# A change to a kernel

A Trainium2 kernel in raw Bass. Each change is traced through the code before it is run; then its result is given, and at the end why.

## The inputs

From the reference program:

~~~python
kernel_name = 'mk_recurrent_d1_jaxref_r4_57a778'
~~~

The reference program's inputs, by name, type and shape:

~~~text
L0_attn_x: float32 [16, 512, 256]
L0_attn_ln0_w: float32 [256]
L0_attn_ln0_b: float32 [256]
L0_attn_ln1_w: float32 [256]
L0_attn_ln1_b: float32 [256]
L0_attn_ln2_w: float32 [256]
L0_attn_ln2_b: float32 [256]
L0_attn_time_decay: float32 [256]
L0_attn_time_first: float32 [256]
L0_attn_tmk: float32 [256]
L0_attn_tmv: float32 [256]
L0_attn_tmr: float32 [256]
L0_attn_Wk: float32 [256, 256]
L0_attn_Wv: float32 [256, 256]
L0_attn_Wr: float32 [256, 256]
L0_attn_Wo: float32 [256, 256]
L0_attn_cmk: float32 [256]
L0_attn_cmr: float32 [256]
L0_attn_Wfk: float32 [1024, 256]
L0_attn_Wfr: float32 [256, 256]
L0_attn_Wfv: float32 [256, 1024]
L0_ffn_Wg: float32 [256, 8]
L0_ffn_W1: float32 [8, 256, 512]
L0_ffn_W2: float32 [8, 512, 256]
~~~

## The kernel

This version passes the check below. Parts that the changes do not touch are left out, as marked.

~~~python
from contextlib import ExitStack
import concourse.bass as bass
from concourse import mybir
F32 = mybir.dt.float32
I32 = mybir.dt.int32
F32R = mybir.dt.float32r
ALU = mybir.AluOpType
ACT = mybir.ActivationFunctionType
AX_X = mybir.AxisListType.X
ds = bass.ds
P = 128
ROUTER_ROUNDS = 3
BIT_ROUND = 4
SELECT_ROUND = BIT_ROUND + 7
# ... lines 15 to 21 stand in the diff
        self.eng, self.sem, self.per_run, self.run, self.waited = eng, sem, per_run, run, waited
        self.k = 0
    def then(self, ins):
        ins.then_inc(self.sem, 1)
        self.k += 1
        return self.k
    def wait(self, k=None):
        self.eng.wait_ge(self.sem, self.run * self.per_run + (self.k if k is None else k))
        if not isinstance(self.run, int):
            self.eng.sem_inc(self.waited)
    def end(self):
        assert self.k == self.per_run, (self.k, self.per_run)
def rwkv_times_moe(nc, x, xT, vec, ln0_w, ln0_b, WkT, WvT, WrT, WoT, WfkT, WfrT, WfvT, Wg, W1, W2,
                   consts, tile_iota, token_ids, pad_rows, sorted_list, xs_rows, out):
    T, C = x.shape
    SEQ = 512
    NB = T // SEQ
    CH = C // P
    J = SEQ // P
# ... lines 41 to 43 left out
    E, _, F = W1.shape
# ... lines 45 to 47 left out
    NT = sorted_list.shape[0] // P
    NCH = NTILE // J
    LT = NTILE // (NB - LIST_ROUND)
    assert CH == 2 and J == 4 and E * NCH == P and NT >= NTILE + E - 1 and NT % RING == 0
    assert NB == 4 * (ROUTER_ROUNDS + 1) and BIT_ROUND == ROUTER_ROUNDS + 1 and NTILE % LT == 0
    with ExitStack() as ctx:
# ... lines 54 to 57 left out
        s_ring = sb("s_ring", [P, 4 * J * C])
# ... lines 59 to 63 left out
        w0_bc = sb("w0_bc", [P, C])
        b0_bc = sb("b0_bc", [P, C])
        cst = sb("cst", [P, 5, P])
        ident, esum, eprefix, prefix, ones = (cst[:, i, :] for i in range(5))
        stats0 = sb("stats0", [P, NTILE, 2])
# ... lines 69 to 77 left out
        mv1 = sb("mv1", [P, J, 2])
# ... lines 79 to 84 left out
        mix_hi, mix_lo = (sb(n, [P, CH, SEQ], F32R) for n in ("mix_hi", "mix_lo"))
# ... lines 86 to 89 left out
        def part(n):
            at[0] += n
            assert at[0] <= ARENA
            return arena[:, at[0] - n:at[0]]
        first_dead = at[0]
        mixA = part(3 * CH * SEQ).rearrange("p (m c t) -> p m c t", m=3, c=CH)
        kvs = part(3 * CH * SEQ).rearrange("p (m c t) -> p m c t", m=3, c=CH)
        E1 = part(CH * SEQ).rearrange("p (c t) -> p c t", c=CH)
        E2 = part(CH * SEQ).rearrange("p (c t) -> p c t", c=CH)
# ... lines 99 to 112 stand in the diff
        wk, wv, wr, wo, wfr = (part(CH * C).rearrange("p (k n) -> p k n", k=CH) for _ in range(5))
        wfk = kf2.rearrange("p h t -> p (h t)")[:, 0:CH * HID].rearrange("p (k n) -> p k n", k=CH)
        wfv = part(HC * C).rearrange("p (k n) -> p k n", k=HC)
        DESK = 10240
        desk = sb("desk", [P, DESK])
        xa = [desk[:, i * 1024:(i + 1) * 1024].rearrange("p (j c) -> p j c", j=J) for i in range(2)]
        xta = [desk[:, 2048 + i * 1024:3072 + i * 1024].rearrange("p (k t) -> p k t", k=CH) for i in range(2)]
        ra = 4096
# ... lines 121 to 126 left out
        logits, probs, work, pexp, selT, oneT, win, mask8 = (routing() for _ in range(8))
# ... lines 128 to 145 left out
        rows = ring(2 * C, RING)
        xn_t = ring(C, 2)
        xnT = [a.rearrange("p (k t) -> p k t", k=CH) for a in ring(C, 2)]
        w1_t = [a.rearrange("p (k f) -> p k f", k=CH) for a in ring(CH * F, 2)]
        hT_t = [a.rearrange("p (f t) -> p f t", f=FK) for a in ring(F, 2)]
        th_t = ring(C, 2)
        out_t = ring(C, RING)
        list_sb = sb("list_sb", [P, NT, 4], I32)
        row_idx = [sb(f"row_idx{i}", [P, 1], I32) for i in range(RING)]
        s_idx = sb("s_idx", [P, RING], I32)
        out_idx = [sb(f"out_idx{i}", [P, 1], I32) for i in range(RING)]
        info_t = [sb(f"info_t{i}", [P, 4]) for i in range(RING)]
        psT = ctx.enter_context(nc.psum_tensor("psT", [P, 2, 512], F32))
        psM = ctx.enter_context(nc.psum_tensor("psM", [P, 3, 512], F32))
        psKV = ctx.enter_context(nc.psum_tensor("psKV", [P, 2, 512], F32))
        psR = ctx.enter_context(nc.psum_tensor("psR", [P, 512], F32))
        names = """waited params_in ident_in consts_in xa_in0 xa_in1 xta_in0 xta_in1 weights_in proj_w_in wg_in halved
# ... lines 163 to 169 stand in the diff
        kf_done relu_done sq_done fr_done sigf_done kv_done s_done s_mult rstd1_step rstd2_step
        rows_zeroed idx_ready s_idx_ready info_ready xn_done turned mlp_in_ready h_done gelu_done y_done tanh_done
        combine_step combined""".split()
        names += [f"{n}{i}" for n in ("gathered", "s_gathered") for i in range(RING)] + [f"rows_out{i}" for i in range(RING)]
        S = {n: sem(n) for n in names}
        def tile_row(b):
            return s_ring[:, ds((b & 3) * (J * C), J * C)]
        def wait_run(eng, s, value):
# ... lines 178 to 183 stand in the diff
        y_ps = [psM[:, 2, 0:C], psR[:, 0:C]]
        def steps(eng, step, first=-3):
            for t in range(first, RING):
                step(t, t % RING, t // RING)
            with eng.Fori(1, NT // RING - 1) as g:
                for i in range(RING):
                    step(RING * g + i, i, g)
            for t in range(NT - RING, NT):
# ... lines 192 to 194 left out
        def _(sp):
            def load_tokens(n):
                if n >= 2:
                    sp.wait_ge(S["a_stats"], n - 1)
                sp.dma_start(xa[n % 2], xrows[:, n * J:(n + 1) * J, :]).then_inc(S[f"xa_in{n % 2}"], 16)
            def load_channels(n):
                if n >= 2:
                    sp.wait_ge(S["logits_done"], n - 1)
                sp.dma_start(xta[n % 2], xT_k[:, :, n * SEQ:(n + 1) * SEQ]).then_inc(S[f"xta_in{n % 2}"], 16)
            def load_weights(ready, *pairs):
                for w_sb, w_dram in pairs:
                    sp.dma_start(w_sb, w_dram.rearrange("(k p) n -> p k n", p=P)).then_inc(S[ready], 16)
            def load_x(b):
                sp.dma_start(x_in, xrows[:, ds(b * J, J), :]).then_inc(S["x_in"], 16)
            def copy_x(b):
                sp.dma_start(xs_store[:, ds(b * J, J), 0:C], xrows[:, ds(b * J, J), :]).then_inc(S["x_out"], 16)
            def x_free(b):
                wait_run(sp, S["embedded"], b)
            def store_s(b):
                wait_run(sp, S["s_done"], b + 1)
                sp.dma_start(xs_store[:, ds(b * J, J), C:2 * C],
                             tile_row(b).rearrange("p (j c) -> p j c", j=J)).then_inc(S["s_out"], 16)
            load_tokens(0)
            sp.dma_start(x_in, xrows[:, 0:J, :]).then_inc(S["x_in"], 16)
            load_tokens(1)
            sp.dma_start(cst[:], consts[:, 0:5 * P].rearrange("p (i q) -> p i q", i=5)).then_inc(S["ident_in"], 16)
            sp.dma_start(wg_sb.rearrange("p (k e) -> p k e", k=CH),
                         Wg.rearrange("(k p) e -> p k e", p=P)).then_inc(S["wg_in"], 16)
            sp.dma_start(vecs[:], vec.rearrange("(c p) n -> p c n", p=P)).then_inc(S["params_in"], 16)
            sp.dma_start(w0_bc[:], ln0_w.partition_broadcast(P)).then_inc(S["params_in"], 16)
            sp.dma_start(b0_bc[:], ln0_b.partition_broadcast(P)).then_inc(S["params_in"], 16)
# ... lines 226 to 231 left out
            load_weights("weights_in", (wo, WoT), (wfv, WfvT), (wfk, WfkT), (wfr, WfrT))
            sp.dma_start(erev, consts[:, 5 * P:5 * P + E]).then_inc(S["consts_in"], 16)
            sp.dma_start(iota_sb[0:1, :], tile_iota).then_inc(S["consts_in"], 16)
            sp.dma_start(ids_sb, token_ids).then_inc(S["consts_in"], 16)
            sp.dma_start(sorted_list, pad_rows).then_inc(S["pads_out"], 16)
            x_free(1)
            load_x(1)
            for n in (4, 5):
# ... lines 240 to 260 stand in the diff
                             W2[e].rearrange("(k p) f -> p k f", p=P)).then_inc(S["w2_in"], 16)
            store_s(NB - 3)
            for b in range(NB - 5, NB):
                copy_x(b)
            sp.wait_ge(S["list_scattered"], 16 * NTILE)
            sp.dma_start(list_sb[:].rearrange("p n w -> p (n w)"),
                         sorted_list.rearrange("(p n) w -> p (n w)", p=P)).then_inc(S["list_in"], 16)
            sp.wait_ge(S["att_done"], CH * NB)
            for e in range(E):
                sp.dma_start(w1_sb.rearrange("p (e k f) -> p e k f", e=E, k=CH)[:, e],
                             W1[e].rearrange("(k p) f -> p k f", p=P)).then_inc(S["w1_in"], 16)
            store_s(NB - 2)
            store_s(NB - 1)
        @block.gpsimd
        def _(pool):
            pool.memset(minus_half[:], -0.5).then_inc(S["pool_const"], 1)
            pool.wait_ge(S["pool_const"], 1)
            mv = mvA.rearrange("p (n s) -> p n s", s=2)
            sv = small.rearrange("p (k n) -> p k n", n=NTILE)
            def norm_scales(g, first, last):
                st = Steps(pool, S["pow_ready"], 8, g, S["waited"])
                n = slice(first * J, (last + 1) * J)
                mean, var, half = mv[:, n, 0], mv[:, n, 1], minus_half[:, n]
# ... lines 284 to 303 left out
            def add_to_list(b, half):
                wait_run(pool, S["list_cur"], b - (LIST_ROUND - 1))
                if isinstance(b, int) and b == LIST_ROUND:
# ... lines 307 to 309 left out
                                            info_cur[:, j, :], None).then_inc(S["list_scattered"], 16)
            def rstd(b, stats, mv, lnw, cf, step, ready):
                st = Steps(pool, S[step], 2, b, S["waited"])
                wait_run(pool, S[stats], b + 1)
                pool.tensor_scalar(lnw[:, 0], mv[:, :, 1], EPS, 1.0, ALU.add, ALU.mult)
                st.then(pool.tensor_scalar(lnw[:, 1], mv[:, :, 0], -1.0, 0.0, ALU.mult, ALU.add))
                st.wait()
                st.then(pool.tensor_tensor(cf[:, 0], lnw[:, 0], minus_half[:, 0:J], ALU.pow))
# ... lines 318 to 323 stand in the diff
                rstd(b, "ln2_stats", mv2, lnw2, cf2, "rstd2_step", "cf2_ready")
            def zero_rows():
                pool.wait_ge(S["att_done"], CH * NB)
# ... lines 327 to 342 stand in the diff
            for b in range(ROUTER_ROUNDS):
                round_(b)
                norm_scales(b + 2, 4 * b + 4, 4 * b + 7)
# ... lines 346 to 354 stand in the diff
                                        bass.IndirectOffsetOnAxis(row_idx[i][:, 0:1], axis=0),
                                        bounds_check=T - 1, oob_is_err=False).then_inc(S[f"gathered{i}"], 16)
            def gather_s(t):
                pool.wait_ge(S["s_idx_ready"], 1)
                pool.indirect_dma_start(rows[t][:, C:2 * C], None, xs_rows.rearrange("t (h c) -> (t h) c", h=2),
                                        bass.IndirectOffsetOnAxis(s_idx[:, t:t + 1], axis=0),
                                        bounds_check=2 * T - 1, oob_is_err=False).then_inc(S[f"s_gathered{t}"], 16)
            def scatter(t, i):
# ... lines 363 to 367 left out
            for t in range(RING):
                gather(t, t, slice(0, C), x[:, :])
            pool.wait_ge(S["x_out"], 16 * NB)
            pool.wait_ge(S["s_out"], 16 * NB)
            for t in range(RING):
                gather_s(t)
            with pool.Fori(0, NT // RING - 1) as g:
# ... lines 375 to 382 left out
        def _(act):
            act.wait_ge(S["params_in"], 48)
            act.activation(wneg[:], vecs[:, :, V["decay"]], ACT.Exp).then_inc(S["decay_exp"], 1)
            def norm0(b):
                wait_run(act, S["fetched"], b + 1)
                wait_run(act, S["x_in"], 16 * b + 16)
                for j in range(J):
                    ins = act.activation(x_in[:, j], x_in[:, j], ACT.Identity,
                                         scale=stats_cur[:, j, 0:1], bias=stats_cur[:, j, 1:2])
                ins.then_inc(S["x0_ready"], 1)
            def norm(b, cf, cf_ready, ready):
                wait_run(act, S[cf_ready], b + 1)
                xs = tile_row(b)
                for j in range(J):
                    ins = act.activation(hn[:, j], xs[:, j * C:(j + 1) * C], ACT.Identity,
                                         scale=cf[:, 0, j:j + 1], bias=cf[:, 1, j:j + 1])
                ins.then_inc(S[ready], 1)
            def affine(b, tr_done, w, bias, ready):
                wait_run(act, S[tr_done], b + 1)
                for c in range(CH):
                    act.activation(hT[:, c, 1:SEQ + 1], psT[:, c, :], ACT.Identity,
                                   scale=vecs[:, c, V[w]:V[w] + 1], bias=vecs[:, c, V[bias]:V[bias] + 1]
                                   ).then_inc(S[ready], 1)
            def norm1(b):
                if not (isinstance(b, int) and b < 2):
                    wait_run(act, S["tr2_done"], b - 1)
                norm(b, cf1, "cf1_ready", "hn1_ready")
            def affine1(b):
                if not (isinstance(b, int) and b < 2):
                    wait_run(act, S["mixr2_done"], b - 1)
                affine(b, "tr1_done", "ln1_w", "ln1_b", "h1_ready")
            def norm2(b):
                if not (isinstance(b, int) and b == NB - 1):
                    wait_run(act, S["tr1_done"], b + 2)
                norm(b, cf2, "cf2_ready", "hn2_ready")
            def affine2(b):
                if not (isinstance(b, int) and b == NB - 1):
                    wait_run(act, S["mix1_done"], 2 * b + 4)
                    wait_run(act, S["mixr1_done"], b + 2)
# ... lines 422 to 432 left out
            def exponents(b, c):
                wait_run(act, S["pre_done"], b * CH + (c + 1))
                act.activation(E2[:, c], qb[c], ACT.Relu, bias=wneg[:, c:c + 1]).then_inc(S["relu2_done"], 1)
            def exps(b):
                act.activation(E1, E1, ACT.Exp).then_inc(S["exp_done"], 1)
                wait_run(act, S["relu2_done"], b * CH + CH)
                act.activation(E2, E2, ACT.Exp, scale=-1.0).then_inc(S["exp_done"], 1)
            def logs(b):
                for c in range(CH):
                    wait_run(act, S["state_done"], b * CH + (c + 1))
                    act.activation(lb[c][:, 1:SEQ + 1], lb[c][:, 1:SEQ + 1], ACT.Ln).then_inc(S["log_done"], 1)
            def shares(b):
                for c in range(CH):
                    wait_run(act, S["gap_done"], b * CH + (c + 1))
                    act.activation(E1[:, c], qb[c], ACT.Tanh, scale=-0.5, bias=half_w[:, c:c + 1]
                                   ).then_inc(S["past_done"], 1)
                for c in range(CH):
                    act.activation(E2[:, c], qb[c], ACT.Tanh, scale=-0.5, bias=half_u[:, c:c + 1]
# ... lines 451 to 465 left out
                for u in range(2):
                    act.wait_ge(S["fr_done"], 2 * b + (u + 1))
                    act.activation(sigf[:, u * 512:(u + 1) * 512], psM[:, (HC + u) % 3, :],
                                   ACT.Tanh, scale=0.5).then_inc(S["sigf_done"], 1)
            def relus(b, *chunks):
                for h in chunks:
                    relu(b, h)
            def squares(b, *chunks):
# ... lines 474 to 482 stand in the diff
                        relus(b - 1, h)
                        squares(b - 1, h - 1)
                shares(b)
                if ffn:
                    relus(b - 1, 6, 7)
                    squares(b - 1, 5, 6, 7)
                if softmax:
                    act.wait_ge(S["route_exp_in"], 1)
                    act.activation(probs, logits, ACT.Exp).then_inc(S["route_exp_out"], 1)
                if ahead:
                    norm1(b + 1)
                if ffn:
# ... lines 495 to 502 stand in the diff
                    take_kvr(b + 1, 2, 4)
                affine2(b)
                for c in range(CH):
                    if ahead:
                        take_kvr(b + 1, 4 + c, 5 + c)
                        exponents(b + 1, c)
# ... lines 509 to 514 stand in the diff
            act.wait_ge(S["weights_in"], 16 * 4)
            act.activation(wfk_hi[:], wfk, ACT.Copy).then_inc(S["wfk_hi_done"], 1)
            take_kvr(0, 0, 2)
            norm0(1)
            take_kvr(0, 2, 4)
            exponents(0, 0)
            exponents(0, 1)
            exps(0)
            take_kvr(0, 4, 6)
            round_(0, ffn=False)
            with act.Fori(1, ROUTER_ROUNDS) as b:
                round_(b)
            round_(ROUTER_ROUNDS, softmax=True)
            with act.Fori(BIT_ROUND, NB - 2) as b:
                round_(b)
            round_(NB - 2, further=False)
            round_(NB - 1, ahead=False)
            relus(NB - 1, 0, 1)
            for h in range(2, HC):
                squares(NB - 1, h - 2)
                relus(NB - 1, h)
            sigmoid_fr(NB - 1)
            squares(NB - 1, HC - 2, HC - 1)
            def xn(t, i, g):
                act.wait_ge(S[f"gathered{i}"], g * 16 + 16)
                wait_run(act, S["info_ready"], t + 1)
                if not (isinstance(t, int) and t < 2):
                    wait_run(act, S["turned"], t - 1)
                nf = info_t[i]
                act.activation(xn_t[i % 2], rows[i][:, 0:C], ACT.Identity, scale=nf[:, 2:3], bias=nf[:, 3:4]
# ... lines 545 to 564 left out
            steps(act, step)
        @block.tensor
        def _(pe):
# ... lines 568 to 609 left out
            def turn(b, ready, done):
                wait_run(pe, S[ready], b + 1)
# ... lines 612 to 615 left out
            def turn1(b):
                if not (isinstance(b, int) and b < 2):
                    wait_run(pe, S["h2_ready"], CH * b - CH)
                turn(b, "hn1_ready", "tr1_done")
# ... lines 620 to 622 left out
            def project(b, *ms):
                for m in ms:
# ... lines 625 to 627 left out
                    else:
                        wait_run(pe, S["mixr1_done"], b + 1)
# ... lines 630 to 644 left out
            def project_out(b):
# ... lines 646 to 649 left out
                for j in range(J):
                    for c in range(CH):
                        ins = pe.matmul(psM[:, 1 + j // 2, (j % 2) * C:(j % 2 + 1) * C],
                                        att[:, c, j * P:(j + 1) * P], wo[:, c, :], start=(c == 0), stop=(c == CH - 1))
# ... lines 654 to 678 left out
            def receptance(b):
                wait_run(pe, S["mixr2_done"], b + 1)
                for u in range(2):
                    pe.wait_ge(S["relu_done"], b * HC + (HC + u - 2))
                    for j in (2 * u, 2 * u + 1):
                        for k in range(CH):
                            ins = pe.matmul(psM[:, (HC + u) % 3, (j % 2) * C:(j % 2 + 1) * C],
# ... lines 686 to 688 left out
            def channel_out(b, j):
# ... lines 690 to 693 left out
                for h in range(HC):
                    ins = pe.matmul(psKV[:, j // 2, (j % 2) * C:(j % 2 + 1) * C], kf2[:, h, j * P:(j + 1) * P],
                                    wfv[:, h, :], start=(h == 0), stop=(h == HC - 1))
                ins.then_inc(S["kv_done"], 1)
            def round_(b, extra, ffn=True, ahead=True):
                if ffn:
                    hidden(b - 1, extra, b)
                    receptance(b - 1)
                    channel_out(b - 1, 0)
                else:
                    extra(b, 0)
                if ahead:
                    turn1(b + 1)
                if ffn and ahead:
                    channel_out(b - 1, 1)
                project_out(b)
                if not ahead:
                    channel_out(b - 1, 1)
                extra(b, 1)
                if ahead:
                    project(b + 1, 0, 1)
                extra(b, 2)
                if ffn:
                    channel_out(b - 1, 2)
                turn2(b)
                if ahead:
                    project(b + 1, 2)
                if ffn:
                    channel_out(b - 1, 3)
                extra(b, 3)
# ... lines 724 to 733 left out
            round_(0, router_point, ffn=False)
            with pe.Fori(1, ROUTER_ROUNDS) as b:
                round_(b, router_point)
            round_(ROUTER_ROUNDS, softmax)
            with pe.Fori(BIT_ROUND, SELECT_ROUND) as b:
                round_(b, sum_bit)
            round_(SELECT_ROUND, route)
            with pe.Fori(LIST_ROUND, NB - 1) as b:
                round_(b, nothing)
            round_(NB - 1, nothing, ahead=False)
# ... lines 744 to 763 left out
            def mlp_out(t, i):
                src = expert_at[0:1, t:t + 1] if isinstance(t, int) else expert_at[0:1, ds(t, 1)]
                w = pe.value_load(src, min_val=0, max_val=(E - 1) * FK * C)
# ... lines 767 to 769 left out
                for f in range(FK):
                    ins = pe.matmul(y_ps[i % 2], hT_t[i % 2][:, f, :], w2_sb[:, ds(w + f * C, C)],
# ... lines 772 to 782 left out
            channel_out(NB - 1, 3)
            pe.wait_ge(S["w2_in"], 16 * E)
            pe.wait_ge(S["relu_done"], HC * NB)
            pe.wait_ge(S["sigf_done"], 2 * NB)
            mlp_in(0, 0)
            steps(pe, step, 0)
        @block.vector
        def _(v):
# ... lines 791 to 798 stand in the diff
                v.wait_ge(S["decay_exp"], 1)
                v.tensor_scalar(half_w[:], wneg[:], 0.5, None, ALU.mult)
                v.tensor_scalar(wneg[:], wneg[:], -1.0, None, ALU.mult)
# ... lines 802 to 808 stand in the diff
                v.tensor_tensor(wfk_lo[:], wfk, wfk_hi[:].bitcast(F32), ALU.subtract).then_inc(S["halved"], 1)
                v.wait_ge(S["halved"], 1)
            def router_weights():
                v.wait_ge(S["wg_mean"], 1)
                for k in range(CH):
                    ins = v.scalar_tensor_tensor(wgc[:, k * E:(k + 1) * E], psR[:, 0:E], -1.0 / C,
                                                 wg_sb[:, k * E:(k + 1) * E], ALU.mult, ALU.add)
                ins.then_inc(S["wg_ready"], 1)
# ... lines 817 to 840 left out
            over_e = lambda a: a.rearrange("p (t o) -> p t o", o=1).to_broadcast([P, NTILE, E])
            sm = lambda k: small[:, k * NTILE:(k + 1) * NTILE]
            def scores():
# ... lines 844 to 851 left out
                v.wait_ge(S["pow_ready"], 8 * (ROUTER_ROUNDS + 2))
                R.then(v.tensor_tensor(te(logits), te(logits), info[:, :, 2:3].to_broadcast([P, NTILE, E]), ALU.mult))
# ... lines 854 to 856 left out
                v.tensor_tensor(te(logits), te(logits), over_e(sm(6)), ALU.subtract).then_inc(S["route_exp_in"], 1)
# ... lines 858 to 872 left out
            t_f, bit, cand, kept, cnt = (tiny[:, k:k + 1] for k in range(5))
            def try_bit(b, point):
# ... lines 875 to 880 left out
                else:
                    wait_run(v, S["bit_summed"], (b - BIT_ROUND) * 4 + bits)
                    v.tensor_scalar(bit.bitcast(I32), bit.bitcast(I32), 1, None, ALU.logical_shift_right)
                    st.then(v.scalar_tensor_tensor(kept, psR[:, 0:1], float(CAP), cand, ALU.is_ge, ALU.mult))
                    st.wait()
                    st.then(v.tensor_tensor(t_f, t_f, kept, ALU.max))
# ... lines 887 to 901 left out
            def count_ties():
                v.wait_ge(S["bit_summed"], 30)
                v.wait_ge(S["bit_counted"], 30)
                R.then(v.scalar_tensor_tensor(kept, psR[:, 0:1], float(CAP), cand, ALU.is_ge, ALU.mult))
                R.wait()
                R.then(v.tensor_tensor(t_f, t_f, kept, ALU.max))
# ... lines 908 to 912 left out
                R.then(v.tensor_tensor_scan(win, ones[:, 0:1].to_broadcast([P, SEQ]), work, 0.0, ALU.mult, ALU.add))
            def select():
# ... lines 915 to 917 left out
                R.then(v.tensor_tensor(tiny[:, 8:9], tiny[:, 7:8], psR[:, 1:2], ALU.subtract))
# ... lines 919 to 923 left out
            def choose():
# ... lines 925 to 943 left out
                R.then(v.tensor_tensor(te(work), te(work),
                                       erev.rearrange("p (o e) -> p o e", o=1).to_broadcast([P, NTILE, E]), ALU.mult))
# ... lines 946 to 954 left out
            def place_tokens():
# ... lines 956 to 969 left out
                R.then(v.tensor_tensor(c8(4), c8(3), c8(2), ALU.subtract))
                R.wait()
                R.then(v.tensor_scalar(c8(5), c8(4), float(P), -1.0, ALU.mult, ALU.add))
                R.then(v.tensor_tensor(work, work, logits, ALU.subtract))
                R.wait()
                R.then(v.tensor_tensor(et(work), et(work), c8(5).rearrange("p (e o) -> p e o", o=1).to_broadcast([P, E, NTILE]),
# ... lines 976 to 994 left out
                R.then(v.tensor_tensor(tw3, iota_sb[0:1, :].rearrange("p (n o) -> p n o", o=1).to_broadcast([1, NT, E]),
                                       c8(3)[0:1, :].rearrange("p (o e) -> p o e", o=1).to_broadcast([1, NT, E]), ALU.is_ge))
# ... lines 997 to 1003 left out
            def list_part(b):
                n = b - LIST_ROUND
                if not (isinstance(b, int) and b == LIST_ROUND):
# ... lines 1007 to 1009 left out
                              info[:].rearrange("p t w -> p (t w)")[:, ds(n * (4 * LT), 4 * LT)].bitcast(I32)
                              ).then_inc(S["list_cur"], 1)
            def listing(b, point):
                if point == 0:
                    list_part(b)
            def fetch(b):
                if not (isinstance(b, int) and b == 0):
                    wait_run(v, S["x0_ready"], b)
# ... lines 1018 to 1027 stand in the diff
                    ins = v.bn_aggr(mv[:, j], bnst[:, j])
                ins.then_inc(S[ready], 1)
# ... lines 1030 to 1036 stand in the diff
                for c in range(CH):
                    v.wait_ge(S[ready], CH * b + (c + 1))
                    st.then(v.tensor_tensor(dmix[:, c], hT[:, c, 1:SEQ + 1], hT[:, c, 0:SEQ], ALU.subtract))
                for i, (dst, m, done) in enumerate(outs):
                    for c in range(CH):
                        if i == 0:
                            st.wait(c + 1)
                        ins = v.scalar_tensor_tensor(dst[:, c], dmix[:, c], vecs[:, c, V[m]:V[m] + 1],
                                                     hT[:, c, 0:SEQ], ALU.mult, ALU.add)
# ... lines 1046 to 1050 left out
            def mix1(b):
                if not (isinstance(b, int) and b < 2):
                    wait_run(v, S["mix2_done"], b - 1)
                mix(b, "h1_ready", "mix1_step", [(mixA[:, 0], "tmk", "mix1_done"), (mixA[:, 1], "tmv", "mix1_done"),
                                                 (mixA[:, 2], "tmr", "mixr1_done")])
            def mix2(b):
                mix(b, "h2_ready", "mix2_step", [(kx, "cmk", "mixk_done"), (mixB_r, "cmr", "mixr2_done")])
                for c in range(CH):
                    v.wait_ge(S["mixk_hi"], CH * b + (c + 1))
                    ins = v.tensor_tensor(mix_lo[:, c], kx[:, c], mix_hi[:, c].bitcast(F32), ALU.subtract)
                ins.then_inc(S["mix2_done"], 1)
            def wkv_start(b):
                st = Steps(v, S["wkv_step"], WKV_STEPS, b, S["waited"])
                for c in range(CH):
                    v.wait_ge(S["kvr_ready"], b * (3 * CH) + (c + 1))
                    st.then(v.tensor_tensor_scan(pp[c][:, 1:SEQ + 1], wneg[:, c:c + 1].to_broadcast([P, SEQ]),
                                                 kvs[:, 0, c, :], -1e38, ALU.add, ALU.max))
                for c in range(CH):
                    st.wait(1 + c)
                    st.then(v.tensor_tensor(qb[c], pp[c][:, 0:SEQ], kvs[:, 0, c, :], ALU.subtract))
                for c in range(CH):
                    st.wait(3 + c)
                    v.tensor_scalar(E1[:, c], qb[c], wneg[:, c:c + 1], 0.0, ALU.add, ALU.min).then_inc(S["pre_done"], 1)
            def wkv_state(b):
                v.wait_ge(S["exp_done"], 2 * b + 2)
                for c in range(CH):
                    v.tensor_tensor_scan(lb[c][:, 1:SEQ + 1], E1[:, c], E2[:, c], 0.0, ALU.mult, ALU.add
                                         ).then_inc(S["state_done"], 1)
            def wkv_gap(b):
                for c in range(CH):
                    wait_run(v, S["log_done"], b * CH + (c + 1))
                    v.tensor_tensor(qb[c], qb[c], lb[c][:, 0:SEQ], ALU.add).then_inc(S["gap_done"], 1)
            def wkv_mix(b):
                st = Steps(v, S["wkv_step"], WKV_STEPS, b, S["waited"])
# ... lines 1085 to 1117 stand in the diff
                for c in range(CH):
                    st.wait(sums[c])
                    v.scalar_tensor_tensor(att[:, c], r[:, c], 1.0, E2[:, c], ALU.add, ALU.mult
                                           ).then_inc(S["att_done"], 1)
# ... lines 1122 to 1136 stand in the diff
                else:
                    extra(b, 1)
                wkv_mix(b)
                if not (isinstance(b, int) and b < 2):
                    extra(b, 1)
            def residual1(b):
                st = Steps(v, S["ln2_step"], 1, b, S["waited"])
                v.wait_ge(S["o_done"], b + 1)
                xs = tile_row(b)
                v.tensor_tensor(xs, xs, psM[:, 1:3, :].rearrange("p b n -> p (b n)"), ALU.add).then_inc(S["x2_done"], 1)
                wait_run(v, S["x2_done"], b + 1)
                moments(b, mv2, st, "ln2_stats")
                st.end()
            def gate_out(b):
                v.wait_ge(S["kv_done"], J * b + J)
                v.wait_ge(S["sigf_done"], 2 * b + 2)
                v.scalar_tensor_tensor(sigf, sigf, 1.0, psKV[:].rearrange("p b n -> p (b n)"), ALU.add, ALU.mult
                                       ).then_inc(S["s_mult"], 1)
            def residual2(b):
# ... lines 1156 to 1162 stand in the diff
                    v.wait_ge(S["params_in"], 48)
                v.tensor_tensor(x_in, x_in, over_j(w0_bc), ALU.mult).then_inc(S["scaled0"], 1)
            def embed_shift(b):
                wait_run(v, S["scaled0"], b + 1)
                v.tensor_tensor(tile_row(b).rearrange("p (j c) -> p j c", j=J), x_in, over_j(b0_bc), ALU.add
                                ).then_inc(S["embedded"], 1)
            def index_of(t):
                return list_sb[:, t, 0:1] if isinstance(t, int) else list_sb[:, ds(t, 1), 0:1].rearrange("p n w -> p (n w)")
# ... lines 1171 to 1183 left out
            def round_(b, extra, ffn=True, ahead=True, further=True):
                wkv(b, extra, ahead, further)
                if ahead:
                    mix1(b + 1)
                residual1(b)
                extra(b, 2)
                if ahead:
                    wkv_start(b + 1)
                else:
# ... lines 1193 to 1198 stand in the diff
            fetch(0)
            statistics(1, 1, 0)
            embed_scale(0)
            embed_shift(0)
            moments1(0)
            statistics(2, 0, 1)
            statistics(3, 1, 1)
            decay_parts()
            mix1(0)
            v.wait_ge(S["pow_ready"], 16)
            fetch(1)
            wkv_start(0)
            prepare()
            round_(0, router_point, ffn=False)
            for b in range(1, ROUTER_ROUNDS):
                if b == 2:
                    v.wait_ge(S["pow_ready"], 24)
                round_(b, router_point)
            round_(ROUTER_ROUNDS, softmax)
            with v.Fori(BIT_ROUND, SELECT_ROUND) as b:
                round_(b, try_bit)
            round_(SELECT_ROUND, route)
            round_(LIST_ROUND, route)
            with v.Fori(LIST_ROUND + 1, NB - 2) as b:
                round_(b, listing)
            round_(NB - 2, listing, further=False)
            round_(NB - 1, listing, ahead=False, further=False)
            gate_out(NB - 2)
            residual2(NB - 2)
            def mlp_input(t, i):
# ... lines 1229 to 1234 left out
                v.tensor_copy(xnT[i % 2].rearrange("p k t -> p (k t)"), psT[:, i % 2, 0:C]
                              ).then_inc(S["mlp_in_ready"], 1)
            def combine(t, i, g):
# ... lines 1238 to 1243 left out
                st.then(v.scalar_tensor_tensor(out_t[i], y_ps[i % 2], info_t[i][:, 1:2],
                                               rows[i][:, C:2 * C], ALU.mult, ALU.mult))
# ... lines 1246 to 1248 left out
                v.tensor_tensor(out_t[i], th, rows[i][:, 0:C], ALU.add).then_inc(S["combined"], 1)
# ... lines 1250 to 1267 left out
            steps(v, step, 0)
def kernel(**inputs):
# ... lines 1270 to 1274 left out
    T, C = x.shape
    E = a["L0_ffn_Wg"].shape[1]
    names = dict(ln1_w="ln1_w", ln1_b="ln1_b", ln2_w="ln2_w", ln2_b="ln2_b", decay="time_decay",
                 first="time_first", tmk="tmk", tmv="tmv", tmr="tmr", cmk="cmk", cmr="cmr")
# ... lines 1279 to 1283 left out
    NT = T // P + E
# ... lines 1285 to 1301 left out
    args = [nc.dram_tensor(n, v.shape, mybir.dt.from_np(v.dtype), kind="ExternalInput").ap() for n, v in feeds.items()]
    args.append(nc.dram_tensor("sorted_list", (NT * P, 4), I32, kind="Internal").ap())
    args.append(nc.dram_tensor("xs_rows", (T, 2 * C), F32, kind="Internal").ap())
    args.append(nc.dram_tensor("out_0_dram", (T, C), F32, kind="ExternalOutput").ap())
# ... lines 1306 to 1308 left out
~~~

## The check

Each version is built for the chip and then run in the instruction-level simulator with its race detector on. The run must end, and the outputs must be finite and agree with the reference within bounds. A version can fail by a data race, a semaphore race, a deadlock, NaN or inf, wrong values, a read of memory that it has not written, or a refusal by the build. The simulator fills memory that was never written with NaN and refuses most reads of bytes that still belong to an earlier tile.

## Change 1, to the kernel above

~~~diff
--- before.py
+++ after.py
@@ -15,7 +15,7 @@
 LIST_ROUND = SELECT_ROUND + 1
 RING = 6
 R_PEXP, R_COUNTS, R_SEL, R_ONEHOT, R_KEPT, R_ALL = 9, 13, 18, 30, 31, 54
-WKV_STEPS = 16
+WKV_STEPS = 14
 PARAMS = ["ln1_w", "ln1_b", "ln2_w", "ln2_b", "decay", "first", "tmk", "tmv", "tmr", "cmk", "cmr"]
 class Steps:
     def __init__(self, eng, sem, per_run, run, waited):
@@ -99,14 +99,13 @@
         qb = [part(SEQ) for _ in range(CH)]
         pp = [part(SEQ + 1) for _ in range(CH)]
         lb = [part(SEQ + 1) for _ in range(CH)]
-        yy = [part(SEQ + 1) for _ in range(CH)]
+        x_in = part(J * C).rearrange("p (j c) -> p j c", j=J)
         att = part(CH * SEQ).rearrange("p (c t) -> p c t", c=CH)
         dmix = part(CH * SEQ).rearrange("p (c t) -> p c t", c=CH)
         kx = part(CH * SEQ).rearrange("p (c t) -> p c t", c=CH)
         hT = part(CH * (SEQ + 1)).rearrange("p (c t) -> p c t", c=CH)
         hn = part(J * C).rearrange("p (j c) -> p j c", j=J)
         moe_end = at[0]
-        x_in = part(J * C).rearrange("p (j c) -> p j c", j=J)
         mixB_r = part(CH * SEQ).rearrange("p (c t) -> p c t", c=CH)
         kf2 = part(HC * SEQ).rearrange("p (h t) -> p h t", h=HC)
         sigf = part(J * C)
@@ -163,7 +162,7 @@
         a_step a_stats logits_done logits_kept wg_mean wg_ready decay_exp pool_const columns_set
         var_ready pow_ready bit_step bit_counted bit_summed route_step route_pe route_exp_in route_exp_out
         probs_turned routed pads_out list_cur list_scattered list_in w1_in w2_in
-        x_in x_out s_out fetched x0_ready scaled0 embedded moments_step ln1_stats cf1_ready hn1_ready tr1_done
+        x_in x_out s_out fetched x0_ready scaled0 embedded moments_step moments_begun ln1_stats cf1_ready hn1_ready tr1_done
         h1_ready mix1_step mix1_done mixr1_done proj_done kvr_ready wkv_step pre_done relu2_done exp_done att_done o_done
         state_done log_done gap_done past_done now_done
         x2_done ln2_step ln2_stats cf2_ready hn2_ready tr2_done h2_ready mix2_step mixk_done mixk_hi wfk_hi_done mix2_done mixr2_done
@@ -178,6 +177,7 @@
             eng.wait_ge(s, value)
             if not isinstance(value, int):
                 eng.sem_inc(S["waited"])
+        over_j = lambda a: a[:].rearrange("p (o c) -> p o c", o=1).to_broadcast([P, J, C])
         xT_k = xT.rearrange("(k p) t -> p k t", p=P)
         xrows = x.rearrange("(n p) c -> p n c", p=P)
         xs_store = xs_rows.rearrange("(n p) c -> p n c", p=P)
@@ -240,21 +240,18 @@
                 load_tokens(n)
                 load_channels(n)
             for b in range(ROUTER_ROUNDS):
-                if b + 2 == 4:
-                    store_s(0)
-                    sp.wait_ge(S["s_out"], 16)
                 x_free(b + 2)
                 load_x(b + 2)
                 for n in range(4 * b + 6, min(4 * b + 10, NB)):
                     load_tokens(n)
                     load_channels(n)
-            store_s(1)
+            store_s(0)
             with sp.Fori(5, NB) as b:
                 x_free(b)
-                wait_run(sp, S["s_out"], (b - 3) * 16)
                 load_x(b)
-                store_s(b - 3)
+                store_s(b - 4)
                 copy_x(b - 5)
+            store_s(NB - 4)
             sp.wait_ge(S["routed"], 1)
             for e in range(E):
                 sp.dma_start(w2_sb.rearrange("p (e k f) -> p e k f", e=E, k=FK)[:, e],
@@ -318,6 +315,18 @@
                 st.wait()
                 pool.tensor_tensor(cf[:, 1], lnw[:, 1], cf[:, 0], ALU.mult).then_inc(S[ready], 1)
                 st.end()
+            def embed_scale(b):
+                wait_run(pool, S["x0_ready"], b + 1)
+                if not (isinstance(b, int) and b == 2):
+                    wait_run(pool, S["moments_begun"], b)
+                pool.tensor_tensor(x_in, x_in, over_j(w0_bc), ALU.mult).then_inc(S["scaled0"], 1)
+            def embed_shift(b):
+                wait_run(pool, S["scaled0"], b + 1)
+                wait_run(pool, S["mixr1_done"], b)
+                if not (isinstance(b, int) and b < 4):
+                    wait_run(pool, S["s_out"], (b - 3) * 16)
+                pool.tensor_tensor(tile_row(b).rearrange("p (j c) -> p j c", j=J), x_in, over_j(b0_bc), ALU.add
+                                   ).then_inc(S["embedded"], 1)
             def rstd1(b):
                 rstd(b, "ln1_stats", mv1, lnw1, cf1, "rstd1_step", "cf1_ready")
             def rstd2(b):
@@ -327,16 +336,24 @@
                 for i in range(RING):
                     ins = pool.memset(rows[i], 0.0)
                 ins.then_inc(S["rows_zeroed"], 1)
-            def round_(b, listing=False, ahead=True):
+            def round_(b, listing=False, ahead=True, further=True):
+                first = isinstance(b, int) and b == 0
                 if listing:
                     add_to_list(b, 0)
+                if further and not first:
+                    embed_scale(b + 2)
                 if ahead:
                     rstd1(b + 1)
                 if listing:
                     add_to_list(b, 1)
                 if not ahead:
                     zero_rows()
+                if further and not first:
+                    embed_shift(b + 2)
                 rstd2(b)
+                if first:
+                    embed_scale(b + 2)
+                    embed_shift(b + 2)
             norm_scales(0, 0, 0)
             rstd1(0)
             norm_scales(1, 1, 3)
@@ -346,9 +363,10 @@
             with pool.Fori(ROUTER_ROUNDS, LIST_ROUND) as b:
                 round_(b)
             round_(LIST_ROUND, listing=True)
-            with pool.Fori(LIST_ROUND + 1, NB - 1) as b:
+            with pool.Fori(LIST_ROUND + 1, NB - 2) as b:
                 round_(b, listing=True)
-            round_(NB - 1, listing=True, ahead=False)
+            round_(NB - 2, listing=True, further=False)
+            round_(NB - 1, listing=True, ahead=False, further=False)
             def gather(t, i, columns=slice(0, 2 * C), source=xs_rows[:, :]):
                 wait_run(pool, S["idx_ready"], t + 1)
                 pool.indirect_dma_start(rows[i][:, columns], None, source,
@@ -474,9 +492,12 @@
                 for h in chunks:
                     square(b, h)
             def round_(b, ffn=True, ahead=True, softmax=False, further=True):
+                first = isinstance(b, int) and b == 0
                 if ffn:
                     relus(b - 1, 0, 1)
                     squares(b - 1, 0)
+                if further and not first:
+                    norm0(b + 2)
                 logs(b)
                 if ffn:
                     for h in range(2, 6):
@@ -495,8 +516,6 @@
                     sigmoid_fr(b - 1)
                 if ahead:
                     affine1(b + 1)
-                    if further:
-                        norm0(b + 2)
                     take_kvr(b + 1, 0, 2)
                 norm2(b)
                 if ahead:
@@ -509,6 +528,8 @@
                     split_mix(b, c)
                 if ahead:
                     exps(b + 1)
+                if first:
+                    norm0(2)
             norm0(0)
             norm1(0)
             affine1(0)
@@ -791,8 +812,7 @@
             v.memset(hT[:, :, 0:1], 0.0)
             for c in range(CH):
                 v.memset(pp[c][:, 0:1], -1e38)
-                v.memset(lb[c][:, 0:1], 0.0)
-                ins = v.memset(yy[c][:, 0:1], 0.0)
+                ins = v.memset(lb[c][:, 0:1], 0.0)
             ins.then_inc(S["columns_set"], 1)
             v.wait_ge(S["columns_set"], 1)
             def decay_parts():
@@ -802,7 +822,7 @@
                 v.tensor_scalar(half_u[:], vecs[:, :, V["first"]], 0.5, None, ALU.mult)
             def prepare():
                 v.wait_ge(S["weights_in"], 16 * 4)
-                v.tensor_scalar(wo.rearrange("p k n -> p (k n)"), wo.rearrange("p k n -> p (k n)"), 0.125, None, ALU.mult)
+                v.tensor_scalar(wo.rearrange("p k n -> p (k n)"), wo.rearrange("p k n -> p (k n)"), 0.25, None, ALU.mult)
                 v.tensor_scalar(wfv.rearrange("p k n -> p (k n)"), wfv.rearrange("p k n -> p (k n)"), 0.5, None,
                                 ALU.mult)
                 v.wait_ge(S["wfk_hi_done"], 1)
@@ -1018,10 +1038,12 @@
                 v.tensor_copy(stats_cur[:].rearrange("p j s -> p (j s)"),
                               stats0[:].rearrange("p t s -> p (t s)")[:, ds(b * (2 * J), 2 * J)]
                               ).then_inc(S["fetched"], 1)
-            def moments(b, mv, st, ready):
+            def moments(b, mv, st, ready, begun=None):
                 xs = tile_row(b)
                 for j in range(J):
                     ins = v.bn_stats(bnst[:, j], xs[:, j * C:(j + 1) * C])
+                    if j == 0 and begun:
+                        ins.then_inc(S[begun], 1)
                 st.then(ins)
                 st.wait()
                 for j in range(J):
@@ -1030,7 +1052,7 @@
             def moments1(b):
                 st = Steps(v, S["moments_step"], 1, b, S["waited"])
                 wait_run(v, S["embedded"], b + 1)
-                moments(b, mv1, st, "ln1_stats")
+                moments(b, mv1, st, "ln1_stats", "moments_begun")
                 st.end()
             def mix(b, ready, step, outs):
                 st = Steps(v, S[step], CH, b, S["waited"])
@@ -1085,33 +1107,29 @@
                 st.k = 2 * CH
                 val, r = kvs[:, 1], kvs[:, 2]
                 v.wait_ge(S["kvr_ready"], b * (3 * CH) + 3 * CH)
-                kept, fresh = [], []
+                kept, steps = [], []
                 for c in range(CH):
                     wait_run(v, S["past_done"], b * CH + (c + 1))
                     kept.append(st.then(v.tensor_scalar(pp[c][:, 1:SEQ + 1], E1[:, c], -0.5, 0.5, ALU.mult, ALU.add)))
                 for c in range(CH):
                     st.wait(kept[c])
-                    fresh.append(st.then(v.scalar_tensor_tensor(E1[:, c], E1[:, c], 1.0, val[:, c], ALU.add, ALU.mult)))
-                means = []
-                for c in range(CH):
-                    st.wait(fresh[c])
-                    means.append(st.then(v.tensor_tensor_scan(yy[c][:, 1:SEQ + 1], pp[c][:, 1:SEQ + 1], E1[:, c],
-                                                              0.0, ALU.mult, ALU.add)))
-                news = []
-                for c in range(CH):
-                    st.wait(means[c])
-                    news.append(st.then(v.scalar_tensor_tensor(val[:, c], val[:, c], 2.0, yy[c][:, 0:SEQ],
-                                                               ALU.mult, ALU.subtract)))
+                    steps.append(st.then(v.tensor_tensor(E1[:, c, 1:SEQ], val[:, c, 1:SEQ], val[:, c, 0:SEQ - 1],
+                                                         ALU.subtract)))
+                dist = []
+                for c in range(CH):
+                    st.wait(steps[c])
+                    dist.append(st.then(v.tensor_tensor_scan(lb[c][:, 1:SEQ + 1], pp[c][:, 0:SEQ], E1[:, c],
+                                                             0.0, ALU.mult, ALU.add)))
                 wait_run(v, S["now_done"], b * CH + CH)
-                steps_to = []
-                for c in range(CH):
-                    st.wait(news[c])
-                    steps_to.append(st.then(v.scalar_tensor_tensor(E2[:, c], E2[:, c], 1.0, val[:, c],
-                                                                   ALU.add, ALU.mult)))
+                back = []
+                for c in range(CH):
+                    st.wait(dist[c])
+                    back.append(st.then(v.scalar_tensor_tensor(E2[:, c], E2[:, c], -1.0, lb[c][:, 1:SEQ + 1],
+                                                               ALU.add, ALU.mult)))
                 sums = []
                 for c in range(CH):
-                    st.wait(steps_to[c])
-                    sums.append(st.then(v.scalar_tensor_tensor(E2[:, c], yy[c][:, 0:SEQ], 2.0, E2[:, c],
+                    st.wait(back[c])
+                    sums.append(st.then(v.scalar_tensor_tensor(E2[:, c], val[:, c], 2.0, E2[:, c],
                                                                ALU.mult, ALU.add)))
                 if not (isinstance(b, int) and b == 0):
                     wait_run(v, S["o_done"], b)
@@ -1122,15 +1140,19 @@
                 st.end()
             def wkv(b, extra, ahead, further):
                 wkv_state(b)
-                if ahead:
-                    embed_scale(b + 1)
+                first = isinstance(b, int) and b == 0
+                if first:
+                    embed_scale(1)
                 extra(b, 0)
                 wkv_gap(b)
+                if first:
+                    embed_shift(1)
                 if ahead:
-                    embed_shift(b + 1)
                     moments1(b + 1)
-                    if further:
-                        fetch(b + 2)
+                    if first:
+                        fetch(2)
+                    if further and not first and not (isinstance(b, int) and b == NB - 3):
+                        fetch(b + 3)
                 if not (isinstance(b, int) and b < 2):
                     gate_out(b - 2)
                     residual2(b - 2)
@@ -1156,7 +1178,6 @@
                 wait_run(v, S["s_mult"], b + 1)
                 xs = tile_row(b)
                 v.tensor_tensor(xs, xs, sigf, ALU.add).then_inc(S["s_done"], 1)
-            over_j = lambda a: a[:].rearrange("p (o c) -> p o c", o=1).to_broadcast([P, J, C])
             def embed_scale(b):
                 wait_run(v, S["x0_ready"], b + 1)
                 if isinstance(b, int) and b == 0:
@@ -1193,6 +1214,8 @@
                     first_indices()
                 extra(b, 3)
                 mix2(b)
+                if isinstance(b, int) and b == 0:
+                    fetch(3)
             statistics(0, 0, 0)
             router_weights()
             v.wait_ge(S["pow_ready"], 8)
~~~

### Trace

1. The diff, in order.
 - `WKV_STEPS` 16→14.
 - Arena: `yy` (2×513 columns) is removed and `x_in` (1024) takes its place below `moe_end`.
 - New semaphore `moments_begun`; `over_j` is hoisted.
 - SP: `store_s` runs one tile later, its `s_out` waits go, and `store_s(NB - 4)` is added.
 - Pool: gains `embed_scale`/`embed_shift` for tiles 2 and up; its last loop becomes `Fori(LIST_ROUND + 1, NB - 2)`.
 - ACT: `norm0(b + 2)` moves to the head of the round; `norm0(2)` ends round 0.
 - Vector: `yy` memset goes; `wo` scale 0.125→0.25; `moments` signals its first `bn_stats`; `wkv_mix` is rewritten; `fetch` runs ahead (`fetch(2)`, `fetch(3)` in round 0, then `fetch(b + 3)`).

2. Step count. `st.k = 2 * CH` = 4, then kept 5,6; steps 7,8; dist 9,10; back 11,12; sums 13,14. `st.end()` asserts 14 = `WKV_STEPS`. Closed.

3. Is the new recurrence the same mathematics? With kept_t = 0.5−0.5·E1_t and d_t = val_t − mean_{t−1}, d_{t+1} = kept_t·d_t + (val_{t+1} − val_t). The scan uses `pp[c][:, 0:SEQ]`, whose column t holds kept_{t−1}. Column 0 is −1e38 times the initial 0.0, which is finite. `E1[:, c, 0]` is not rewritten and holds tanh of about +5e37, that is 1, so d_0 = 1 rather than val_0. It does no harm: kept_0 = 0 and E2_0 = 1, so `(E2 - 1) * lb` is 0 at t = 0. The sum 2·val + (E2−1)·d is twice the output, and `(r + 1)` doubles it again, so 0.25 is right. Values close.

4. Do the in-place buffers race? `lb` is rewritten after `past_done`, which follows `gap_done`, so the gap has read it. Back reads `lb` and is waited by `st.wait(back[c])` before the next `wkv_state`. Column 0 of `lb` stays 0. `val` is now read by sums, later than before. ACT's `take_kvr(b + 1, 2, 4)` follows `norm2(b)`, which waits `cf2_ready`, hence `ln2_stats`, `o_done` and the attention of round b. Sums precede `att_done`. Closed.

5. Arena. `x_in` uses 1024 of the 1026 columns freed, so `moe_end` falls by 2 and the total falls by 1026. The MoE layout lines are left out, so its exact margin cannot be formed. Pool's last `x_in` use, `embed_shift(15)`, comes before its tail gathers. No fault shows.

6. Could the new Pool order deadlock? Middle trip b = 5: `embed_scale(7)` needs `x0_ready` 8 from ACT's `norm0(7)` at the head of round 5. That needs `fetched` 8 (`fetch(7)`, Vector round 4) and `load_x(7)` after `embed_shift(6)`, in Pool round 4. It also waits `moments_begun` 7, from `moments1(6)` in Vector round 5, which needs `embedded` 7, already posted. `rstd1(6)` then follows, and `embed_shift(7)` waits `mixr1_done` 7 from `mix1(6)`, which needs only `rstd1(6)`. In round 0 `rstd2(0)` comes before `embed_scale(2)`, and ACT issues `norm0(2)` last. No cycle.

7. Is the ring row free? `embed_shift(b)` waits `s_out` ≥ (b−3)·16, so stores 0..b−4 have landed and row b&3 is free. In the SP loop at b = 5, `x_free(5)` needs `embed_shift(4)`, which needs store 0; `store_s(0)` stands before the loop. At b = 6, `store_s(1)` was issued at b = 5. The last loop trip stores tile 11, then `NB - 4` = 12 and the remaining three follow. Closed.

8. Operands. Pool's added `tensor_tensor` calls use only SBUF (`x_in`, `w0_bc`, `b0_bc`, `s_ring`), legal for an engine without PSUM access. `w0_bc` is ordered through Vector's `params_in` wait and later work that Pool waits on.

9. `fetch` reads `stats0`. Who orders those bytes? Vector waits `pow_ready` 8, then 16 before `fetch(1)`, then `if b == 2: v.wait_ge(S["pow_ready"], 24)`. Pool's `norm_scales(g, ...)` posts 8 per group: group 0 for block 0, group 1 for blocks 1..3, and group 2 for blocks 4..7. Group 2 is `norm_scales(b + 2, 4 * b + 4, 4 * b + 7)` at b = 0, issued after Pool's `round_(0)`. The store line inside `norm_scales` is left out, but these waits guard `stats0` and nothing else printed in Vector needs them there.

10. Old timing: `fetch(4)` was in round 2, just after the wait for 24. New timing: round 1 executes `fetch(b + 3)` = `fetch(4)` with only 16 waited. `fetch(2)` and `fetch(3)` in round 0 are covered by group 1; `fetch(4)` is not.

11. Does another chain order `fetch(4)` behind group 2? Before it in round 1, `moments1(2)` waits `embedded` 3. That is Pool's `embed_shift(2)`, the last work of Pool `round_(0)` and so before `norm_scales(2, 4, 7)`. `fetch(4)` itself waits `x0_ready` 4, from ACT `norm0(3)`: it needs `fetched` 4, done in Vector round 0, and `load_x(3)`, released by the same `embedded` 3. ACT's earlier `norm1(1)` uses `cf1_ready` from Pool round 0. None of these passes through Pool work after group 2 begins. `router_point` at point 0 is partly unseen, but the explicit wait kept at b == 2 suggests it has none. The Trainium skill's overview says engines run in parallel and synchronize only through semaphores. So Vector may read columns 32..39 of `stats0` while Pool writes them.

12. Later trips: `fetch(5)` in round 2 is behind the wait for 24, and `fetch(8)` in round 5 is after `scores` waited 40. Only `fetch(4)` is exposed.

13. The tail: Vector's `Fori(LIST_ROUND + 1, NB - 2)` is `Fori(13, 14)`. The guard `isinstance(b, int) and b == NB - 3` can bite only if a one-trip loop hands out an int. With a register, `fetch(16)` reads columns 128..135 of the 128-column `stats0`, out of bounds. Whether the builder bounds this offset is not shown.

14. Weighing: the unordered `fetch(4)` follows from printed lines and occurs in round 1, long before round 13. The out-of-bounds fetch depends on the loop builder and could come earlier only as a build refusal. The forecast is a data race on `stats0` between Pool's group 2 scales and Vector's `fetch(4)`.

Verdict before the run: it fails with a data race (chance of passing: 13 in 100).

### Result

The version failed with a data race.

~~~text
RaceCondition: Single-core race (core 0)
READ(stats0) without proper synchronization with prior op WRITE(stats0) which is Pool instruction #48, but this READ is only synchronized with Pool instructions through #40.
Prior Instruction I-304 :  PL TensorTensor wait:S[pow_ready]>=22 out=[dt.float32@stats0_set+32:[[128, 128], [2, 16]]] in=[dt.float32@desk_set+8528:[[10240, 128], [1, 16]], dt.float32@info_set+66:[[256, 128], [4, 16]]] op=AluOpType.mult  update:S[pow_ready]++1
Current Instruction I-4900 : DVE TensorCopy wait:S[x0_ready]>=4 out=[dt.float32@stats_cur_set:[[8, 128], [1, 8]]] in=[dt.float32@stats0_set+32:[[128, 128], [1, 8]]]  update:S[fetched]++1
~~~

## Trying a fix

Steps 10 and 11 found this: I-4900 is `fetch(4)`, reading `stats0` from column 32; I-304 is group 2's write at `pow_ready` 22. The wait for 24 must precede that fetch. Step 13's possible `fetch(16)` would be another early-fetch slip; a literal `NB - 3` makes its guard bite whatever a one-trip loop hands out.

~~~diff
--- before.py
+++ after.py
@@ -1153,4 +1153,6 @@
                         fetch(2)
                     if further and not first and not (isinstance(b, int) and b == NB - 3):
+                        if isinstance(b, int) and b == 1:
+                            v.wait_ge(S["pow_ready"], 24)
                         fetch(b + 3)
                 if not (isinstance(b, int) and b < 2):
@@ -1235,6 +1237,4 @@
             round_(0, router_point, ffn=False)
             for b in range(1, ROUTER_ROUNDS):
-                if b == 2:
-                    v.wait_ge(S["pow_ready"], 24)
                 round_(b, router_point)
             round_(ROUTER_ROUNDS, softmax)
@@ -1243,6 +1243,5 @@
             round_(SELECT_ROUND, route)
             round_(LIST_ROUND, route)
-            with v.Fori(LIST_ROUND + 1, NB - 2) as b:
-                round_(b, listing)
+            round_(NB - 3, listing)
             round_(NB - 2, listing, further=False)
             round_(NB - 1, listing, ahead=False, further=False)
~~~

The wait for 24 covers all of group 2 before `fetch(4)`. Deadlock is unlikely: `fetch(4)` already needs `load_x(3)`, which SP issues after `load_tokens(9)` has waited `a_stats` 8, and `moments1(2)` already needs Pool's round 0. The one-trip loop becomes a call with 13, as rounds 12 and 14 already use integers. The main risk is a later fault hidden by the race, such as arena aliasing or wrong values. Chance of passing: 77 in 100.

The patched version deadlocked.

~~~text
DeadlockException: Deadlock detected!
simulate(): machine quiescent with 52 timeline(s) still parked — deadlock:
  core 0 I-1703: parked on SemWait { wait: SyncWait { sync_type: semaphore, id: 141, ant_name: Some("fetched"), wait_mode: sem_ge_imm, wait_value: Some(18), wait_reg: None }, receive_overhead_ns: 4 }
  core 0 I-203: parked on SemWait { wait: SyncWait { sync_type: semaphore, id: 187, ant_name: Some("s_done"), wait_mode: sem_ge_imm, wait_value: Some(14), wait_reg: None }, receive_overhead_ns: 0 }
  core 0 I-3396: parked on DeviceAcquire { device: Engine { engine: PE, component: WAIT_STAGE }, role: OTHER, parts: DeviceParts { mask: 65535, mode: 0 } }
  core 0 I-3396: parked on SemWait { wait: SyncWait { sync_type: semaphore, id: 182, ant_name: Some("relu_done"), wait_mode: sem_ge_imm, wait_value: Some(115), wait_reg: None }, receive_overhead_ns: 29 }
[cut]
~~~

### A second try, on top of the first

The first fault is gone: the run passed `fetch(4)` and reached the last rounds, where a fault that the race hid shows. The message, which is cut, has I-1703 parked on `fetched` 18. `norm0(b)` waits `fetched` ≥ b+1, so this is `norm0(17)`, called as `norm0(b + 2)` at b = 15. Vector fetches tiles 0 to 15 only, so `fetched` stops at 16. The change moved `norm0(b + 2)` out of `if ahead:` to the head of ACT's round, under `further and not first`. `round_(NB - 1, ahead=False)` keeps `further=True`; formerly `ahead=False` shut the call out. ACT stops there, and the waits on `relu_done` 115 and `s_done` 14 follow. A repair must pass `further=False` to that call, as Vector and Pool already do.

~~~diff
--- before.py
+++ after.py
@@ -550,5 +550,5 @@
                 round_(b)
             round_(NB - 2, further=False)
-            round_(NB - 1, ahead=False)
+            round_(NB - 1, ahead=False, further=False)
             relus(NB - 1, 0, 1)
             for h in range(2, HC):
~~~

With `further=False`, ACT's round 15 starts with its relus and squares and then `logs(15)`, whose producers Vector posts in its own last round. `norm0(15)` still runs in round 13, inside `Fori(BIT_ROUND, NB - 2)`, so every tile is normalised once. Nothing else printed reads `further` in ACT's round. What remains is the tail that no run has reached: the MoE arena, where `x_in` now lies below `moe_end`, and the final values. Chance of passing: 83 in 100.

The patched version passed the check.

The run confirms the wait before `fetch(4)` and ACT's `further=False` taken together. The patched version was not run on a chip. Both cure. The wait gives up Vector's freedom to pass `fetch(4)` before group 2 ends. Replacing the one-trip loop by `round_(NB - 3, listing)` was never run alone, and no run shows that it was needed. The second try's "must" is too strict: by the printed code, guarding `norm0(b + 2)` by `ahead` as well would also keep it out of the last round.

## Why change 1 failed

When one engine writes bytes that another reads, a semaphore wait, or a chain of such waits, has to order the two. Before the change, the wait for 24 at the head of Vector's round 2 stood before `fetch(4)` in that round. The change to `fetch(b + 3)` moved the read one round earlier and left the wait behind.

A chip could be harmed: the Trainium skill's architecture overview says engines run in parallel and synchronize only through semaphores, so Vector may copy what stood in those columns before Pool's write.

The second fault has its own rule: a wait for a count above all that the program posts never ends.

The trace in hindsight. The forecast was right for the first fault, and steps 10 and 11 decided it.

Step 6 is false in "needs only `rstd1(6)`": `mix1(6)` also waits for `mix2_done` and `h1_ready`. Its "No cycle" is not refuted, since the hang was a wait for a count that is never posted and not a cycle, but no step followed ACT's last round, where the run of the first try hung. Even with enough fetches, `norm0(17)` would wait for `x_in` 288, while SP's 16 loads give 256.

Step 9 rested on a left-out store line, which the message confirms. Step 13's doubt about `fetch(16)` was never decided by a printed run, since both tries replaced the loop by a call with an integer.

To carry over. When a change moves a read to an earlier round, check that a wait, direct or through a chain, still orders the write of its bytes before it. When a call is lifted out of a guarded block, check each case that the old guard shut out, with default arguments counted.
